# A change to a kernel

A Trainium2 kernel in Tile for eight cores. Each change is traced through the code before it is run; then its result is given, and at the end why.

## The reference

~~~python
import numpy as np
import jax
import jax.numpy as jnp
def _softmax(x, axis=-1):
    return jax.nn.softmax(x, axis=axis)
def _gelu(x):
    return jax.nn.gelu(x, approximate=True)
def _silu(x):
    return jax.nn.silu(x)
def _sigmoid(x):
    return jax.nn.sigmoid(x)
def _layernorm(x, axis=-1, eps=1e-5):
    m = jnp.mean(x, axis=axis, keepdims=True)
    v = jnp.var(x, axis=axis, keepdims=True)
    return (x - m) / jnp.sqrt(v + eps)
def _scatter_add(tgt, idx, src, axis=0):
    return tgt.at[idx].add(src)
def _segment_sum(src, seg, n):
    return jax.ops.segment_sum(src, seg, n)
kernel_name = 'mk_rec_standalone_d1_rec_0c4865'
def setup_float32(seed: int = 0):
    np.random.seed(seed)
    _w = jnp.asarray
    def _rec_inputs():
        import jax
        import jax.numpy as jnp
        _rk = jax.random.key(0)
        r_inputs = -0.000292821 + 1.00034 * jax.random.normal(jax.random.fold_in(_rk, 1), (4096, 32, 64), jnp.float32)
        return r_inputs
    r_inputs = _rec_inputs()
    def _L0_rec_setup():
        import jax, jax.numpy as jnp
        import numpy as np
        F = 32
        def _pair_indices(f):
            i_idx, j_idx = np.triu_indices(f, k=1)
            return (jnp.asarray(i_idx), jnp.asarray(j_idx))
        key = jax.random.key(0)
        k1, k2 = jax.random.split(key)
        B, D = (2048, 64)
        P = F * (F - 1) // 2
        inputs = jax.random.normal(k1, (B, F, D), dtype=jnp.float32)
        W = jax.random.normal(k2, (P, D, D), dtype=jnp.float32) * (1.0 / np.sqrt(D))
        return {'inputs': inputs, 'W': W}
    _L0_rec_all = _L0_rec_setup()
    _L0_rec_in = {k: v for k, v in _L0_rec_all.items() if k in ('W', )}
    del _L0_rec_all
    return {
        "r_inputs": r_inputs,
        "L0_rec_W": _L0_rec_in["W"],
    }
def reference_float32(r_inputs, L0_rec_W):
    import jax
    import jax.numpy as jnp
    def _L0_rec_ref(inputs, W):
        import jax, jax.numpy as jnp
        import numpy as np
        F = 32
        def _pair_indices(f):
            i_idx, j_idx = np.triu_indices(f, k=1)
            return (jnp.asarray(i_idx), jnp.asarray(j_idx))
        i_idx, j_idx = _pair_indices(F)
        vi = inputs[:, i_idx, :]
        vj = inputs[:, j_idx, :]
        vdotw = jnp.einsum('bpd,pde->bpe', vi, W)
        inter = vdotw * vj
        B = inputs.shape[0]
        return inter.reshape(B, -1)
    y = _L0_rec_ref(r_inputs, L0_rec_W)
    return y
def setup_inputs():
    return {k: jnp.asarray(v).astype(jnp.bfloat16) for k, v in setup_float32(0).items()}
def reference(**inputs):
    out = reference_float32(**{k: v.astype(jnp.float32) for k, v in inputs.items()})
    return jax.tree.map(lambda v: v.astype(jnp.bfloat16), out)
~~~

## The kernel

This version passes the check below.

~~~python
from concourse import bass, mybir, masks
from concourse.libnrt import ArmIdentity
from concourse.kernels.custom_comms.operand import get_peer_info
GROUPS = [list(range(8))]
F, D, B = 32, 64, 4096
NT = 4
P_PAIRS = F * (F - 1) // 2
NCH = 8
CU = P_PAIRS // NCH
CC = CU * D
def input_shard_spec():
    return {"r_inputs": (("core_a", "core_b", "hbm"), None, None)}
def off(i):
    return i * (2 * F - i - 1) // 2
def segments(p0, p1):
    res = []
    for i in range(F - 1):
        a, b = max(p0, off(i)), min(p1, off(i + 1))
        if a < b:
            res.append((i, a - off(i), b - off(i)))
    return res
def wbase(i):
    return sum(F - 1 - k for k in range(i % 2, i, 2)) * D
def kernel(tc, ins, outs):
    nc = tc.nc
    bf = mybir.dt.bfloat16
    f32 = mybir.dt.float32
    x, w, out = ins["r_inputs"], ins["L0_rec_W"], outs[0]
    xf = x.rearrange("b f d -> b (f d)")
    WC = sum(F - 1 - k for k in range(0, F, 2)) * D
    pid = nc.sync.partition_id()
    arms = [ArmIdentity(k, n=128) for k in range(128)]
    phys = {a.logical: a.pa for a in arms}
    with (
        tc.tile_pool(name="const", bufs=1) as cpool,
        tc.tile_pool(name="xp", bufs=NT) as xpool,
        tc.tile_pool(name="xt", bufs=2) as xtpool,
        tc.tile_pool(name="stg", bufs=3) as spool,
        tc.tile_pool(name="ps", bufs=2, space=bass.MemoryType.PSUM) as ppool,
    ):
        ident = cpool.tile([128, 128], bf, name="ident")
        masks.make_identity(nc, ident[:])
        W = cpool.tile([128, WC], bf, name="W")
        slots = [None] + [cpool.tile([128, CC], bf, name=f"slot{r}") for r in range(1, 8)]
        xts = []
        for t in range(NT):
            xt_ = xpool.tile([128, F * D], bf, name="x")
            nc.sync.dma_start(out=xt_[:], in_=xf[t * 128:(t + 1) * 128, :])
            xts.append(xt_)
            if t == 0:
                for i in range(F - 1):
                    n = F - 1 - i
                    h = (i % 2) * D
                    nc.scalar.dma_start(
                        out=W[h:h + D, wbase(i):wbase(i) + n * D].rearrange("d (p e) -> d p e", e=D),
                        in_=w[off(i):off(i) + n].rearrange("p d e -> d p e"))
        with tc.collective(replica_groups=GROUPS, shared_outs=[s[:] for s in slots[1:]], sems=9) as cc:
            credit, local = cc.sems[7], cc.sems[8]
            for t in range(NT):
                xb = xts[t]
                xT = xtpool.tile([128, 16 * 128], bf, name="xT")
                for g in range(2):
                    pt = ppool.tile([128, 2048], bf, name="pt", tag="ps")
                    for q in range(8):
                        c = g * 8 + q
                        nc.tensor.transpose(pt[:, q * 128:(q + 1) * 128], xb[:, c * 128:(c + 1) * 128], ident[:])
                    nc.scalar.copy(xT[:, g * 1024:(g + 1) * 1024], pt[:, 0:1024])
                for c in range(NCH):
                    k = t * NCH + c
                    stg = spool.tile([128, CC], bf, name="stg")
                    p0 = c * CU
                    for (i, j0, j1) in segments(p0, p0 + CU):
                        n = (j1 - j0) * D
                        h = (i % 2) * D
                        ps = ppool.tile([128, 2048], f32, name="ps", tag="ps")
                        for s in range(0, n, 512):
                            e = min(n, s + 512)
                            nc.tensor.matmul(
                                ps[:, s:e],
                                lhsT=xT[h:h + D, (i // 2) * 128:(i // 2 + 1) * 128],
                                rhs=W[h:h + D, wbase(i) + j0 * D + s: wbase(i) + j0 * D + e],
                                start=True, stop=True)
                        o = (off(i) + j0 - p0) * D
                        xo = (i + 1 + j0) * D
                        nc.vector.tensor_mul(stg[:, o:o + n], ps[:, 0:n], xb[:, xo:xo + n])
                    for arm in tc.SwitchCoreId([mybir.EngineType.Pool], n=128):
                        r = arm.logical % 8
                        chip = arm.logical - r
                        if r == 0:
                            for q in range(1, 8):
                                peer = get_peer_info(arm.pa, phys[chip + q])
                                if k > 0:
                                    m = peer.peer_dma_mask
                                    cc.remote_sem_update(credit, pid=peer.peer_pid, routing_id=peer.peer_routing_id,
                                                         dma_engine_mask=m & -m, release=[slots[q][:]], local_sem=local)
                            if k > 0:
                                cc.wait_inc(local, 7, block_collective=True)
                            for q in range(1, 8):
                                back = get_peer_info(phys[chip + q], arm.pa)
                                cc.wait_inc(cc.sems[q - 1], back.peer_dma_mask.bit_count(), acquire=[slots[q][:]])
                        else:
                            peer = get_peer_info(arm.pa, phys[chip])
                            if k > 0:
                                cc.wait_inc(credit, 1, block_collective=True)
                            cc.remote_dma(slots[r][:], stg[:], remote_sem=cc.sems[r - 1], pid=peer.peer_pid,
                                          routing_id=peer.peer_routing_id, dma_engine_mask=peer.peer_dma_mask, local_sem=local)
                            cc.wait_inc(local, peer.peer_dma_mask.bit_count(), acquire_for_writing=[stg[:]],
                                        block_collective=True)
                    cols = slice(c * CC, (c + 1) * CC)
                    for q in range(8):
                        src = stg if q == 0 else slots[q]
                        row = q * NT * 128 + t * 128
                        nc.sync.dma_start(out=out[row:row + 128, cols], in_=src[:], cond=(pid == 0))
~~~

## The check

Each version is built for the chip and then run in the instruction-level simulator with its race detector on. The run must end, and the outputs must be finite and agree with the reference within bounds. A version can fail by a data race, a semaphore race, a deadlock, NaN or inf, wrong values, a read of memory that it has not written, or a refusal by the build. The simulator fills memory that was never written with NaN and refuses most reads of bytes that still belong to an earlier tile. Tile gives a tile its slot at its first write; tiles of one tag take their slots in the order in which the code first writes them, while other ready work may be reordered; a deadlock over slots is found when the kernel is built.

## Change 1, to the kernel above

~~~diff
--- before.py
+++ after.py
@@ -8,8 +8,10 @@
 NCH = 8
 CU = P_PAIRS // NCH
 CC = CU * D
+CUTS = [0, 8, 32, CU]
+X_FROM = {5: 1, 2: 2, 3: 3}
 def input_shard_spec():
-    return {"r_inputs": (("core_a", "core_b", "hbm"), None, None)}
+    return {}
 def off(i):
     return i * (2 * F - i - 1) // 2
 def segments(p0, p1):
@@ -19,95 +21,170 @@
         if a < b:
             res.append((i, a - off(i), b - off(i)))
     return res
-def wbase(i):
-    return sum(F - 1 - k for k in range(i % 2, i, 2)) * D
+def w_layout():
+    lay, widths = [], []
+    for c in range(NCH):
+        at, pos = [0, 0], {}
+        for i, j0, j1 in segments(c * CU, (c + 1) * CU):
+            pos[i] = at[i % 2] - j0 * D
+            at[i % 2] += (j1 - j0) * D
+        lay.append(pos)
+        widths.append(at)
+    return lay, widths
 def kernel(tc, ins, outs):
     nc = tc.nc
     bf = mybir.dt.bfloat16
     f32 = mybir.dt.float32
+    POOL = mybir.EngineType.Pool
     x, w, out = ins["r_inputs"], ins["L0_rec_W"], outs[0]
     xf = x.rearrange("b f d -> b (f d)")
-    WC = sum(F - 1 - k for k in range(0, F, 2)) * D
+    lay, widths = w_layout()
     pid = nc.sync.partition_id()
-    arms = [ArmIdentity(k, n=128) for k in range(128)]
-    phys = {a.logical: a.pa for a in arms}
+    phys = {a.logical: a.pa for a in (ArmIdentity(k, n=128) for k in range(128))}
+    NSUB = len(CUTS) - 1
     with (
         tc.tile_pool(name="const", bufs=1) as cpool,
-        tc.tile_pool(name="xp", bufs=NT) as xpool,
         tc.tile_pool(name="xt", bufs=2) as xtpool,
         tc.tile_pool(name="stg", bufs=3) as spool,
         tc.tile_pool(name="ps", bufs=2, space=bass.MemoryType.PSUM) as ppool,
     ):
         ident = cpool.tile([128, 128], bf, name="ident")
-        masks.make_identity(nc, ident[:])
-        W = cpool.tile([128, WC], bf, name="W")
-        slots = [None] + [cpool.tile([128, CC], bf, name=f"slot{r}") for r in range(1, 8)]
-        xts = []
-        for t in range(NT):
-            xt_ = xpool.tile([128, F * D], bf, name="x")
-            nc.sync.dma_start(out=xt_[:], in_=xf[t * 128:(t + 1) * 128, :])
-            xts.append(xt_)
-            if t == 0:
-                for i in range(F - 1):
-                    n = F - 1 - i
+        W = [cpool.tile([128, max(widths[c])], bf, name=f"W{c}") for c in range(NCH)]
+        xts = [cpool.tile([128, F * D], bf, name=f"x{t}") for t in range(NT)]
+        xh = cpool.tile([128, F * D], bf, name="xh")
+        slots = cpool.tile([128, 7, CC], bf, name="slots")
+        shared = [slots[:]] + [W[c][:] for c in range(1, NCH)] + [xts[t][:] for t in range(1, NT)]
+        def load_w(c, p0, p1, cond=None):
+            for i, j0, j1 in segments(p0, p1):
+                h = (i % 2) * D
+                b = lay[c][i]
+                kw = {} if cond is None else {"cond": cond}
+                nc.scalar.dma_start(
+                    out=W[c][h:h + D, b + j0 * D:b + j1 * D].rearrange("d (p e) -> d p e", e=D),
+                    in_=w[off(i) + j0:off(i) + j1].rearrange("p d e -> d p e"), **kw)
+        with tc.collective(replica_groups=GROUPS, shared_outs=shared, sems=8 + 1 + (NSUB - 1) + (NCH - 1) + (NT - 1)) as cc:
+            arr = [None] + list(cc.sems[0:7])
+            credit, local = cc.sems[7], cc.sems[8]
+            sub_sem = list(cc.sems[9:9 + NSUB - 1])
+            w_sem = [None] + list(cc.sems[9 + NSUB - 1:9 + NSUB - 1 + NCH - 1])
+            x_sem = [None] + list(cc.sems[9 + NSUB - 1 + NCH - 1:])
+            masks.make_identity(nc, ident[:])
+            XA = (CUTS[1] + 1) * D
+            nc.sync.dma_start(out=xts[0][:, 0:XA], in_=xf[bass.ds(pid * (NT * 128), 128), 0:XA])
+            load_w(0, CUTS[0], CUTS[1])
+            nc.sync.dma_start(out=xts[0][:, XA:F * D], in_=xf[bass.ds(pid * (NT * 128), 128), XA:F * D])
+            for s in range(1, NSUB):
+                load_w(0, CUTS[s], CUTS[s + 1])
+            def transposes(t, xT, c0, c1, copy):
+                for g in range(c0, c1, 8):
+                    n = min(8, c1 - g)
+                    pt = ppool.tile([128, 2048], bf, name="pt", tag="ps")
+                    for q in range(n):
+                        c = g + q
+                        nc.tensor.transpose(pt[:, q * 128:(q + 1) * 128], xts[t][:, c * 128:(c + 1) * 128], ident[:])
+                    copy(xT[:, g * 128:(g + n) * 128], pt[:, 0:n * 128])
+            def compute(t, c, p0, p1, xT, stg):
+                for (i, j0, j1) in segments(p0, p1):
+                    n = (j1 - j0) * D
                     h = (i % 2) * D
-                    nc.scalar.dma_start(
-                        out=W[h:h + D, wbase(i):wbase(i) + n * D].rearrange("d (p e) -> d p e", e=D),
-                        in_=w[off(i):off(i) + n].rearrange("p d e -> d p e"))
-        with tc.collective(replica_groups=GROUPS, shared_outs=[s[:] for s in slots[1:]], sems=9) as cc:
-            credit, local = cc.sems[7], cc.sems[8]
+                    b = lay[c][i] + j0 * D
+                    ps = ppool.tile([128, 2048], f32, name="ps", tag="ps")
+                    for s in range(0, n, 512):
+                        e = min(n, s + 512)
+                        nc.tensor.matmul(ps[:, s:e], lhsT=xT[h:h + D, (i // 2) * 128:(i // 2 + 1) * 128],
+                                         rhs=W[c][h:h + D, b + s:b + e], start=True, stop=True)
+                    o = (off(i) + j0 - c * CU) * D
+                    xo = (i + 1 + j0) * D
+                    nc.vector.tensor_mul(stg[:, o:o + n], ps[:, 0:n], xts[t][:, xo:xo + n])
+            def send(peer, dst, src, sem):
+                cc.remote_dma(dst, src, remote_sem=sem, pid=peer.peer_pid, routing_id=peer.peer_routing_id,
+                              dma_engine_mask=peer.peer_dma_mask, local_sem=local)
+                cc.wait_inc(local, peer.peer_dma_mask.bit_count(), acquire_for_writing=[src], block_collective=True)
+            def core_arms():
+                for arm in tc.SwitchCoreId([POOL], n=128):
+                    r = arm.logical % 8
+                    chip = arm.logical - r
+                    peers = [get_peer_info(arm.pa, phys[chip + q]) for q in range(8)]
+                    back = [get_peer_info(phys[chip + q], arm.pa).peer_dma_mask.bit_count() for q in range(8)]
+                    yield r, peers, back
+            def store(src, row, c0, c1):
+                nc.sync.dma_start(out=out[row:row + 128, c0:c1], in_=src, cond=(pid == 0))
+            def store_all(t, c0, c1, s0):
+                rows = out.rearrange("(r t p) c -> p r t c", r=8, p=128)
+                nc.sync.dma_start(out=rows[:, 1:8, t, c0:c1], in_=slots[:, :, s0:s0 + c1 - c0], cond=(pid == 0))
+            def aux(k, r, peers, back):
+                for c in range(1, NCH):
+                    if max(c - 2, 0) != k:
+                        continue
+                    halves = [W[c][h * D:(h + 1) * D, 0:widths[c][h]] for h in range(2)]
+                    if r == 0:
+                        cc.wait_inc(w_sem[c], 2 * back[c], acquire=halves)
+                    elif r == c:
+                        for a in halves:
+                            send(peers[0], a, a, w_sem[c])
+                if k == 3:
+                    for q, t in X_FROM.items():
+                        if r == 0:
+                            cc.wait_inc(x_sem[t], back[q], acquire=[xts[t][:]])
+                        elif r == q:
+                            send(peers[0], xts[t][:], xh[:], x_sem[t])
+            pid_a = None
             for t in range(NT):
-                xb = xts[t]
                 xT = xtpool.tile([128, 16 * 128], bf, name="xT")
-                for g in range(2):
-                    pt = ppool.tile([128, 2048], bf, name="pt", tag="ps")
-                    for q in range(8):
-                        c = g * 8 + q
-                        nc.tensor.transpose(pt[:, q * 128:(q + 1) * 128], xb[:, c * 128:(c + 1) * 128], ident[:])
-                    nc.scalar.copy(xT[:, g * 1024:(g + 1) * 1024], pt[:, 0:1024])
+                if t == 0:
+                    transposes(t, xT, 0, 1, nc.vector.tensor_copy)
+                    transposes(t, xT, 1, 9, nc.scalar.copy)
+                    transposes(t, xT, 9, 16, nc.scalar.copy)
+                else:
+                    transposes(t, xT, 0, 16, nc.scalar.copy)
                 for c in range(NCH):
                     k = t * NCH + c
                     stg = spool.tile([128, CC], bf, name="stg")
-                    p0 = c * CU
-                    for (i, j0, j1) in segments(p0, p0 + CU):
-                        n = (j1 - j0) * D
-                        h = (i % 2) * D
-                        ps = ppool.tile([128, 2048], f32, name="ps", tag="ps")
-                        for s in range(0, n, 512):
-                            e = min(n, s + 512)
-                            nc.tensor.matmul(
-                                ps[:, s:e],
-                                lhsT=xT[h:h + D, (i // 2) * 128:(i // 2 + 1) * 128],
-                                rhs=W[h:h + D, wbase(i) + j0 * D + s: wbase(i) + j0 * D + e],
-                                start=True, stop=True)
-                        o = (off(i) + j0 - p0) * D
-                        xo = (i + 1 + j0) * D
-                        nc.vector.tensor_mul(stg[:, o:o + n], ps[:, 0:n], xb[:, xo:xo + n])
-                    for arm in tc.SwitchCoreId([mybir.EngineType.Pool], n=128):
-                        r = arm.logical % 8
-                        chip = arm.logical - r
+                    if k == 0:
+                        for s in range(NSUB):
+                            compute(t, c, CUTS[s], CUTS[s + 1], xT, stg)
+                            store(stg[:, CUTS[s] * D:CUTS[s + 1] * D], t * 128, CUTS[s] * D, CUTS[s + 1] * D)
+                        pid_a = nc.scalar.partition_id()
+                        for c2 in range(1, NCH):
+                            load_w(c2, c2 * CU, (c2 + 1) * CU, cond=(pid_a != 0))
+                        for t2 in range(1, NT):
+                            nc.scalar.dma_start(out=xts[t2][:], in_=xf[bass.ds(pid_a * (NT * 128) + t2 * 128, 128), :],
+                                                cond=(pid_a != 0))
+                        nc.scalar.dma_start(out=xh[:], in_=xf[bass.ds((pid_a % NT) * 128, 128), :], cond=(pid_a > 1))
+                        for s in range(NSUB):
+                            a, b = CUTS[s] * D, CUTS[s + 1] * D
+                            for r, peers, back in core_arms():
+                                sem = arr if s == NSUB - 1 else [sub_sem[s]] * 8
+                                if r == 0:
+                                    if s < NSUB - 1:
+                                        cc.wait_inc(sub_sem[s], sum(back[1:]), acquire=[slots[:, :, a:b]])
+                                    else:
+                                        for q in range(1, 8):
+                                            cc.wait_inc(arr[q], back[q], acquire=[slots[:, q - 1, a:b]])
+                                else:
+                                    send(peers[0], slots[:, r - 1, a:b], stg[:, a:b], sem[r])
+                                if s == NSUB - 1:
+                                    aux(k, r, peers, back)
+                            if s < NSUB - 1:
+                                store_all(t, a, b, a)
+                            else:
+                                for q in range(1, 8):
+                                    store(slots[:, q - 1, a:b], q * NT * 128 + t * 128, a, b)
+                        continue
+                    compute(t, c, c * CU, (c + 1) * CU, xT, stg)
+                    for r, peers, back in core_arms():
                         if r == 0:
                             for q in range(1, 8):
-                                peer = get_peer_info(arm.pa, phys[chip + q])
-                                if k > 0:
-                                    m = peer.peer_dma_mask
-                                    cc.remote_sem_update(credit, pid=peer.peer_pid, routing_id=peer.peer_routing_id,
-                                                         dma_engine_mask=m & -m, release=[slots[q][:]], local_sem=local)
-                            if k > 0:
-                                cc.wait_inc(local, 7, block_collective=True)
+                                m = peers[q].peer_dma_mask
+                                cc.remote_sem_update(credit, pid=peers[q].peer_pid, routing_id=peers[q].peer_routing_id,
+                                                     dma_engine_mask=m & -m, release=[slots[:, q - 1, :]], local_sem=local)
+                            cc.wait_inc(local, 7, block_collective=True)
                             for q in range(1, 8):
-                                back = get_peer_info(phys[chip + q], arm.pa)
-                                cc.wait_inc(cc.sems[q - 1], back.peer_dma_mask.bit_count(), acquire=[slots[q][:]])
+                                cc.wait_inc(arr[q], back[q], acquire=[slots[:, q - 1, :]])
                         else:
-                            peer = get_peer_info(arm.pa, phys[chip])
-                            if k > 0:
-                                cc.wait_inc(credit, 1, block_collective=True)
-                            cc.remote_dma(slots[r][:], stg[:], remote_sem=cc.sems[r - 1], pid=peer.peer_pid,
-                                          routing_id=peer.peer_routing_id, dma_engine_mask=peer.peer_dma_mask, local_sem=local)
-                            cc.wait_inc(local, peer.peer_dma_mask.bit_count(), acquire_for_writing=[stg[:]],
-                                        block_collective=True)
-                    cols = slice(c * CC, (c + 1) * CC)
-                    for q in range(8):
-                        src = stg if q == 0 else slots[q]
-                        row = q * NT * 128 + t * 128
-                        nc.sync.dma_start(out=out[row:row + 128, cols], in_=src[:], cond=(pid == 0))
+                            cc.wait_inc(credit, 1, block_collective=True)
+                            send(peers[0], slots[:, r - 1, :], stg[:], arr[r])
+                        aux(k, r, peers, back)
+                    store(stg[:], t * 128, c * CC, (c + 1) * CC)
+                    for q in range(1, 8):
+                        store(slots[:, q - 1, :], q * NT * 128 + t * 128, c * CC, (c + 1) * CC)
~~~

### Trace

1. Hunks in order.
- `CUTS`, `X_FROM`: split points of chunk 0, and the cores that forward an x tile to core 0.
- `input_shard_spec` returns `{}`: each core sees all 4096 rows, so row offsets now carry `pid`.
- `w_layout` replaces `wbase`: one W tile per chunk, even features on partitions 0-63, odd on 64-127.
- Pools: `xp` goes; `xts`, `xh`, eight `W{c}` and one `slots` [128, 7, CC] live in `const`. `shared` grows to slots, W1..W7 and x1..x3.
- Semaphores: 9 becomes 8+1+2+7+3 = 21.
- First loads move inside the collective; transposes of t=0 are split 1/8/7; k=0 is split into three sub-steps.
- `aux` forwards W and x to core 0; `store_all` joins seven stores.

2. Sharding. Core `pid` loads tile 0 from `pid * (NT * 128)` and tile t2 from `pid_a * 512 + t2 * 128`. Core 7, t2=3 gives 3584+384 = 3968, ending at 4096. Output row for slot q is `q * NT * 128 + t * 128`, the same range. Both address registers belong to the engine that issues the DMA (`nc.sync` for `pid`, `nc.scalar` for `pid_a`). The offset is right for values 0 to 7.

3. Space. CC = 62*64 = 3968 elements, 7936 bytes. Even taking every W at its 7936-byte bound: 63488 + slots 55552 + x 16384 + xh 4096 + xT 8192 + stg 23808 + ident 256 = 171776 bytes. The SBUF limit after the scratch is about 208 KiB, so the sum fits. PSUM remains two 8 KiB slots, which fill 16 KiB.

4. W layout, chunk 0: segments are (0,0,31), (1,0,30), (2,0,1). `pos[0]`=0, `pos[1]`=0 in the odd half, `pos[2]`=31*64. Chunk 1 is pairs 62..123: `off(2)`=61 gives (2,1,29), (3,0,28), (4,0,6); `pos[2]` = 0-64, and j0=1 brings the first column back to 0. Load and matmul both use `lay[c][i] + j*D`. Each half is filled densely from 0 to `widths[c][h]`, so the forwarded `halves` hold no unloaded column.

5. Is a sub-step of k=0 reading columns that no load has written? `XA` = 9*64 = 576. Sub-step 0 is pairs (0,1..8), reading x columns 64:576 and xT block 0. `transposes(0,1)` writes block 0, `(1,9)` blocks 1..8, `(9,16)` blocks 9..15: all sixteen. Sub-step 2 needs i=2, block 1, partitions 0-63. W pieces 0:8, 8:32, 32:62 match the three `load_w` calls. All reads have a writer, and Tile tracks the dependencies by region.

6. PSUM legality. A transpose tile uses at most 8*128 bf16 = 2 KiB, one bank. Matmul pieces step by 512 fp32 and start on bank edges; each has `start=True` over its own bank. The longest segment is 31*64 = 1984 columns, inside 2048. `nc.vector.tensor_copy` reads bf16 from PSUM and writes SBUF; `tensor_mul` has only one PSUM input. The Trainium skill's rule of at most one PSUM tensor input for VectorE is kept. Tag `ps` is rotated by first writes in program order, each tile consumed by one copy or multiply, so no slot cycle arises.

7. Core 0 never loads W1..W7 nor x1..x3: `cond=(pid_a != 0)`. Who writes them there? For W: `max(c - 2, 0) != k` gives c=1,2 at k=0, c=3 at k=1, c=7 at k=5. `compute` for W[c] first runs at k=c in t=0, after its acquire in program order: W1 at k=1 after k=0, W7 at k=7 after k=5. For x: core 5 holds `xh` tile 5%4=1, core 2 tile 2, core 3 tile 3, exactly `X_FROM`. They arrive at k=3, and x1 is first used at k=8. `xh` is loaded under `pid_a > 1`, which covers 2, 3 and 5.

8. Could a remote write to core 0's W or x collide with a local access? The local DMA into these tiles is skipped on core 0, and no earlier contents are read. Each is sent only once, so no credit is needed for reuse. Readers on core 0 follow `cc.wait_inc(w_sem[c], 2 * back[c], acquire=halves)` or the x wait. On the sender, `acquire_for_writing=[src]` waits on `local`. Other cores receive nothing in their W. No pair remains unordered in the printed lines. Whether the collective admits a skipped local write to a shared tile before its acquire is not shown.

9. Semaphores. `sub_sem[s]` is incremented by seven cores, but its only wait is `sum(back[1:])`, which needs every increment. `w_sem[c]` has two sends of `back[c]` each and one wait for both. Each `x_sem[t]` has one send. `arr[q]` gets one increment group at s=2 of k=0, next at k=1 only after credit. `local` on a sender is drained after each send; on core 0 it takes 7 credit updates and one wait of 7. The slice after `9 + 2 + 7` leaves three entries for x.

10. Slot reuse, k=0 to k=1. The three sub-steps write disjoint columns 0:512, 512:2048, 2048:3968. The k=1 credit carries `release=[slots[:, q - 1, :]]`, which follows all stores of that slot, including both `store_all` calls. The sender waits `credit` 1 before writing. Middle trip k=9: credit, send, `arr`, store, as before. Last k=31: `aux` does nothing, and the stores follow the acquires.

11. Deadlock by order? At k=0 core 0 waits sub 0, sub 1, arr 1..7, w 1, w 2. Cores 1 and 2 perform sub sends, the main send, then their halves, none needing credit. At k=3 core 0 grants credits, waits `arr`, then w5, then x1, x2, x3; core 5 sends main, W5 halves, then `xh`. Core 2's x send waits for nothing from core 0 after its credit. No cycle.

12. `store_all`: `(r t p) c -> p r t c` with r=8, p=128 leaves t=4; `rows[:, 1:8, t, c0:c1]` is [128, 7, width], as is `slots[:, :, s0:...]`. Dim 0 alone steps partitions on the SBUF side. Slot q-1 meets r=q.

13. Builder points: `peers` now calls `get_peer_info` for a core with itself, and `pid_a % NT` is a register expression. The lines that decide either are left out; no printed line refuses them, and the self entry is never used to send.

14. Weighing: nothing found fails on the printed lines. The riskiest new access is core 0's matmul reading W[c] written by core c; it is closed by the `w_sem[c]` wait with `acquire=halves`, at least one k earlier. Remaining doubt lies in the unseen builder checks of step 13 and in shared tiles written locally. The forecast is that the version passes.

Verdict before the run: it passes the check (chance of passing: 69 in 100).

### Result

The version passed the check.

## Why change 1 passed

A near version read memory that it had not written, or went out of bounds:

~~~text
concourse.bass_interp.WorkerFailure: Worker process crashed during simulation: 2 (exit code 1), 3 (exit code 1)
Worker 2 raised RuntimeError: Attempt to read data for sbuf tensor W1_110 (id: 8) accessed memory that's uninitialized
(The other workers' errors are in this exception's `raised`, and on stderr.)
~~~

From that version to this one:

~~~diff
--- before.py
+++ after.py
@@ -145,4 +145,11 @@
                             compute(t, c, CUTS[s], CUTS[s + 1], xT, stg)
                             store(stg[:, CUTS[s] * D:CUTS[s + 1] * D], t * 128, CUTS[s] * D, CUTS[s + 1] * D)
+                        pid_a = nc.scalar.partition_id()
+                        for c2 in range(1, NCH):
+                            load_w(c2, c2 * CU, (c2 + 1) * CU, cond=(pid_a != 0))
+                        for t2 in range(1, NT):
+                            nc.scalar.dma_start(out=xts[t2][:], in_=xf[bass.ds(pid_a * (NT * 128) + t2 * 128, 128), :],
+                                                cond=(pid_a != 0))
+                        nc.scalar.dma_start(out=xh[:], in_=xf[bass.ds((pid_a % NT) * 128, 128), :], cond=(pid_a > 1))
                         for s in range(NSUB):
                             a, b = CUTS[s] * D, CUTS[s + 1] * D
@@ -164,11 +171,4 @@
                                 for q in range(1, 8):
                                     store(slots[:, q - 1, a:b], q * NT * 128 + t * 128, a, b)
-                        pid_a = nc.scalar.partition_id()
-                        for c2 in range(1, NCH):
-                            load_w(c2, c2 * CU, (c2 + 1) * CU, cond=(pid_a != 0))
-                        for t2 in range(1, NT):
-                            nc.scalar.dma_start(out=xts[t2][:], in_=xf[bass.ds(pid_a * (NT * 128) + t2 * 128, 128), :],
-                                                cond=(pid_a != 0))
-                        nc.scalar.dma_start(out=xh[:], in_=xf[bass.ds((pid_a % NT) * 128, 128), :], cond=(pid_a > 1))
                         continue
                     compute(t, c, c * CU, (c + 1) * CU, xT, stg)
~~~

The forwarding of weights is where it could most easily have broken. At k=0, `max(c - 2, 0) != k` lets c=1 and c=2 through, so in the last sub-step two cores run `send(peers[0], a, a, w_sem[c])` with their own W1 and W2 as the source. Only `load_w(c2, c2 * CU, (c2 + 1) * CU, cond=(pid_a != 0))` fills those tiles on cores other than 0. In the passing version these loads stand after the sub-step loop that computes and before the sub-step loop that sends, so each send is a read that comes after a write, and Tile orders the pair.

The near version differs only in having that block after the sending loop, just before `continue`. Each send was then written ahead of its load, and no write preceded the read. The message says that worker 2 read W1 uninitialized, and that two workers, 2 and 3, crashed. That likely matches the two cores that forward at k=0; how workers number against logical cores is not printed.

The rule comes from the code and the message: dependencies follow the written order, and a load written later cannot feed an earlier send. On core 0, `cc.wait_inc(w_sem[c], 2 * back[c], acquire=halves)` holds the later matmuls; removing it is not run.

On a chip. No chip run of this version is shown, and a pass in the simulator leaves that open.

The trace in hindsight. The pass was forecast, but the deciding place was only half closed. Step 7 asks who writes W1 to W7 on core 0, and step 14 closes the access by the `w_sem[c]` wait; no step checks that the forwarding core's `load_w` is written before its `aux` send. The near version failed on the source side.

Step 11 is false in "core 0 waits sub 0, sub 1, arr 1..7, w 1, w 2": those `wait_inc` calls have no `block_collective=True`, so they declare counts and hold no engine. The same step is false in the same way where it says that core 0 at k=3 "waits `arr`, then w5, then x1, x2, x3"; the only `wait_inc` there with `block_collective=True` is the one on `local` for 7. Its finding of no cycle survives.

The sums recount: 171776 bytes, 21 semaphores, 3968 columns. The doubts of steps 8 and 13, a skipped local write to a shared tile, `get_peer_info` with itself and the register expression `pid_a % NT`, rested on left-out lines; the pass settles all three for this checker.

To carry over. When a change makes cores forward tiles to a peer, check for the first forwarded trip that the sender's own load is written before the send in program order, as well as that the receiver's reads follow the acquire.
